# A change to a kernel

A Trainium2 kernel in Tile. Each change is traced through the code before it is run; then its result is given, and at the end why.

## The inputs

From the reference program:

~~~python
kernel_name = 'mk_perceiver_d1_seqx_r2_68bc5c'
~~~

The reference program's inputs, by name, type and shape:

~~~text
x: float32 [8, 64, 512]
ctx_1024: float32 [8, 1601, 512]
L0_xattn_W: float32 [512, 512]
L0_xattn_b: float32 [512]
L0_attn_wq: float32 [512, 1024]
L0_attn_wk: float32 [512, 1024]
L0_attn_wv: float32 [512, 1024]
L0_attn_wo: float32 [1024, 512]
L0_attn_proj: float32 [64, 64]
L0_attn_w1: float32 [512, 2048]
L0_attn_b1: float32 [2048]
L0_attn_w2: float32 [2048, 512]
L0_attn_b2: float32 [512]
L0_attn_g1: float32 [512]
L0_attn_beta1: float32 [512]
L0_attn_g2: float32 [512]
L0_attn_beta2: float32 [512]
L0_ffn_w_router: float32 [512, 8]
L0_ffn_w0: float32 [8, 512, 1024]
L0_ffn_w1: float32 [8, 512, 1024]
L0_ffn_wo: float32 [8, 1024, 512]
~~~

## The kernel

This version passes the check below. Parts that the changes do not touch are left out, as marked.

~~~python
from contextlib import ExitStack
import concourse.bass as bass
import concourse.tile as tile
from concourse import mybir
from concourse.masks import make_identity
from concourse._compat import with_exitstack
F32 = mybir.dt.float32
AF = mybir.ActivationFunctionType
ALU = mybir.AluOpType
AX = mybir.AxisListType
P = 128
B, S, D = 8, 64, 512
LK = 1601
NT = B * S // P
KC = D // P
GK = 512
NG = LK // GK
TAIL = LK - NG * GK - 1
SW = -(-LK // 4)
WIDTHS = [min(SW, LK - SW * g) for g in range(4)]
H, DH = 16, 64
FF = 2048
NE, FE = 8, 1024
NQ = 4
FQ = FE // NQ
R = P // NQ
REST = 3 * R
NI = B * S // P
COLS = 4 * KC + FF // P + KC * NE
HELD = 8
NBIG = 7
LN_EPS = 1e-5
RING = 12
AHEAD = 6
@with_exitstack
def perceiver_kernel(
    ctx: ExitStack,
    tc: tile.TileContext,
    x: bass.AP,
    context: bass.AP,
    context_t: bass.AP,
    context_tail: bass.AP,
    xw: bass.AP,
    xw_t: bass.AP,
    xb: bass.AP,
    wq: bass.AP,
    wk: bass.AP,
    wv: bass.AP,
    wo: bass.AP,
    proj: bass.AP,
    w1: bass.AP,
    w2: bass.AP,
    b2: bass.AP,
    columns: bass.AP,
    e_up: bass.AP,
    e_wo: bass.AP,
    out: bass.AP,
):
    nc = tc.nc
    const = ctx.enter_context(tc.tile_pool(name="const", bufs=1))
    resid = ctx.enter_context(tc.tile_pool(name="resid", bufs=1))
    ring = ctx.enter_context(tc.tile_pool(name="ring", bufs=RING))
    tails = ctx.enter_context(tc.tile_pool(name="tails", bufs=2))
    small = ctx.enter_context(tc.tile_pool(name="small", bufs=2))
    banks = ctx.enter_context(ExitStack())
    ps = banks.enter_context(tc.tile_pool(name="ps", bufs=4, space=bass.MemoryType.PSUM))
    dram = ctx.enter_context(tc.tile_pool(name="dram", bufs=1, space=bass.MemoryType.DRAM))
    mn_dram = dram.tile([B * S, D + NE], F32, name="mn_dram")
    def mm_bank(name):
        return ps.tile([P, 512], F32, tag="mm", name=name)
    def acc_bank(name):
        return ps.tile([P, 512], F32, tag="acc", name=name)
# ... lines 73 to 79 left out
    xs = resid.tile([P, NT, D], F32, name="xs")
    for t in range(0, NT, 2):
        nc.sync.dma_start(xs[:, t : t + 2, :], x[:, t : t + 2, :])
    moe = ctx.enter_context(tc.tile_pool(name="moe", bufs=1))
    mid = ctx.enter_context(ExitStack())
    xinp = mid.enter_context(tc.tile_pool(name="xinp", bufs=1))
    xin = xinp.tile([P, NT, D], F32, name="xin")
    la = mid.enter_context(tc.tile_pool(name="la", bufs=1))
    h_t = la.tile([P, KC, B * S], F32, name="h_t")
    v_sb = la.tile([P, NT, H * DH], F32, name="v_sb")
    xas = ctx.enter_context(ExitStack())
    xa = xas.enter_context(tc.tile_pool(name="xa", bufs=1))
    xa2 = xas.enter_context(tc.tile_pool(name="xa2", bufs=2))
    w_sb = xa.tile([P, KC, D], F32, tag="w", name="w_sb")
    nc.sync.dma_start(w_sb, xw)
    w_t = xa.tile([P, KC, D], F32, name="w_t")
    xb_bc = const.tile([P, D], F32, name="xb_bc")
    col = const.tile([P, COLS], F32, name="col")
    streamed, order, issued = {}, [], [0]
    held, freed = [], set()
    def stream(key, src):
        order.append((key, src))
    def stream_keys(t, g):
        if t < NT:
            for h in range(2):
                src = context_t[2 * t + h, D * SW * g : D * (SW * g + WIDTHS[g])]
                stream(("ctxT", t, g, h), src.rearrange("(p c k) -> p c k", p=P, c=KC))
    def stream_rows(t, g):
        for h in range(2):
            src = context[2 * t + h, g * GK : (g + 1) * GK, :]
            stream(("ctx", t, g, h), src.rearrange("(p c) d -> p c d", c=GK // P))
    stream_keys(0, 0)
    stream("xb", xb.partition_broadcast(P))
    for g in range(1, 4):
        stream_keys(0, g)
    stream("col", columns)
    for g in range(2):
        stream_keys(1, g)
    for t in range(NT):
        stream_rows(t, 0)
        if t == 0:
            stream("xw_t", xw_t)
        stream_keys(t + 1, 2)
        stream_rows(t, 1)
        stream_keys(t + 1, 3)
        stream_rows(t, 2)
        stream(("tail", t), context_tail[t])
        for g in range(2):
            stream_keys(t + 2, g)
        if t == NT - 2:
            for n in range(2):
                stream(("wv", n), wv[n])
    for n in range(2):
        stream(("wq", n), wq[n])
        stream(("wk", n), wk[n])
    for r in range(2):
        stream(("wo", r), wo[r])
    for n in range(FF // 512):
        stream(("w1", n), w1[n])
        stream(("w2", n), w2[n])
    for e in range(NE):
        for q in range(NQ):
            stream(("e_up", e, q), e_up[e, q])
            if q % 2:
                stream(("e_wo", e, q // 2), e_wo[e, q // 2])
    place = {key: i for i, (key, _) in enumerate(order)}
    places_of = {"xb": xb_bc, "col": col, "xw_t": w_t}
    def in_ring(key):
        return key[0] not in places_of and key not in places_of and key[0] != "tail"
    def issue_to(n):
        while issued[0] < min(n, len(order)):
            key, src = order[issued[0]]
            if in_ring(key) and len(held) >= RING:
                if held[0] not in freed:
                    return
                held.pop(0)
            if key in places_of:
                t_ = places_of[key]
                nc.sync.dma_start(t_, src)
            elif key[0] == "tail":
                t_ = tails.tile([P, 2, D], F32, tag="tail", name="_".join(str(k) for k in key))
                nc.sync.dma_start(t_, src)
            else:
                width = WIDTHS[key[2]] if key[0] == "ctxT" else 512
                t_ = ring.tile([P, 4, width], F32, tag="ring", name="_".join(str(k) for k in key))
                nc.sync.dma_start(t_, src)
                held.append(key)
            streamed[key] = t_
            issued[0] += 1
    def done(*keys):
        freed.update(keys)
    def need(*key):
        if key[0] not in ("ctxT", "ctx", "tail", "wv"):
            done(*[k for k in held if place[k] < place[key] - AHEAD + 1])
            issue_to(place[key] + 1 + AHEAD)
        else:
            issue_to(len(order))
        return streamed[key]
    ident = const.tile([P, P], F32, name="ident")
    make_identity(nc, ident)
    eps = const.tile([P, 1], F32, name="eps")
    nc.gpsimd.memset(eps, LN_EPS)
    warm0 = const.tile([P, 1], F32, name="warm0")
    nc.scalar.activation(warm0, eps, AF.Sqrt)
    b2_bc = const.tile([P, D], F32, name="b2_bc")
    g1_c, beta1_c, g2_c, beta2_c = (col[:, i * KC : (i + 1) * KC] for i in range(4))
    b1_c = col[:, 4 * KC : 4 * KC + FF // P]
    router = col[:, 4 * KC + FF // P :].rearrange("p (c e) -> p c e", c=KC)
    proj2 = const.tile([P, DH], F32, name="proj2")
    mask = const.tile([P, S], F32, name="mask")
    nc.gpsimd.memset(mask, 1.0)
    for h in range(2):
        nc.gpsimd.affine_select(
            out=mask[h * S : (h + 1) * S, :],
            in_=mask[h * S : (h + 1) * S, :],
# ... lines 195 to 200 left out
    enum = const.tile([P, NE], F32, name="enum")
    for e in range(NE):
        nc.gpsimd.memset(enum[:, e : e + 1], float(e))
    ones = const.tile([P, P], F32, name="ones")
    nc.gpsimd.memset(ones, 1.0)
    earlier = const.tile([P, P], F32, name="earlier")
    nc.gpsimd.affine_select(
        out=earlier,
        in_=ones,
# ... lines 210 to 215 left out
    slot = const.tile([P, P], F32, name="slot")
    nc.gpsimd.iota(
        slot, pattern=[[1, P]], base=1, channel_multiplier=0, allow_small_or_imprecise_dtypes=True
    )
    slot0 = const.tile([P, P], F32, name="slot0")
    nc.gpsimd.iota(
        slot0, pattern=[[1, P]], base=0, channel_multiplier=0, allow_small_or_imprecise_dtypes=True
    )
    token = const.tile([P, NT], F32, name="token")
    nc.gpsimd.iota(
        token, pattern=[[P, NT]], base=1, channel_multiplier=1, allow_small_or_imprecise_dtypes=True
    )
    spare = const.tile([P, 1], F32, name="spare")
    nc.gpsimd.iota(
        spare, pattern=[[0, 1]], base=B * S, channel_multiplier=1, allow_small_or_imprecise_dtypes=True
    )
    fold = const.tile([P, R], F32, name="fold")
    nc.gpsimd.tensor_tensor(fold, ident[:, 0:R], ident[:, R : 2 * R], ALU.add)
    for q in range(2, NQ):
        nc.gpsimd.tensor_tensor(fold, fold, ident[:, q * R : (q + 1) * R], ALU.add)
    named = const.tile([P, NT, 2], F32, name="named")
    nc.gpsimd.memset(named, 0.0)
    nc.gpsimd.tensor_copy(named[:, :, 0], token)
    number = const.tile([P, NE, NI - 1], F32, name="number")
    nc.gpsimd.iota(
        number,
        pattern=[[NI, NE], [1, NI - 1]],
# ... lines 243 to 246 left out
    which_e = const.tile([P, NE, NI - 1], F32, name="which_e")
    nc.gpsimd.iota(
        which_e,
        pattern=[[1, NE], [0, NI - 1]],
# ... lines 251 to 255 left out
    def evacuate(dst, src):
        turn[0] += 1
        if turn[0] % 2:
            nc.vector.tensor_copy(dst, src)
        else:
            nc.scalar.copy(dst, src)
    def layernorm(dst, src, name):
        mv = small.tile([P, NT, 2], F32, tag="mv", name=f"mv_{name}")
        for t in range(NT):
            st = small.tile([P, 6], F32, tag="st", name=f"st_{name}_{t}")
            nc.vector.bn_stats(st, src[:, t, :])
            nc.vector.bn_aggr(mv[:, t, :], st)
        std = small.tile([P, NT], F32, tag="std", name=f"std_{name}")
        nc.scalar.activation(std, mv[:, :, 1], AF.Sqrt, bias=eps)
        rstd = small.tile([P, NT], F32, tag="rstd", name=f"rstd_{name}")
# ... lines 271 to 275 left out
    def transposed(dst, src, name, scale=None, shift=None):
        for c in range(KC):
            bank = mm_bank(f"tr_{name}_{c}")
            for t in range(NT):
                nc.tensor.transpose(bank[:, t * P : (t + 1) * P], src[:, t, c * P : (c + 1) * P], ident)
            if scale is None:
                evacuate(dst[:, c, :], bank)
            else:
                nc.vector.tensor_scalar(
                    dst[:, c, :], bank, scale[:, c : c + 1], shift[:, c : c + 1], ALU.mult, ALU.add
                )
    def statistics(src, name):
        st = small.tile([P, 6], F32, tag="st", name=f"st_{name}")
        nc.vector.bn_stats(st, src)
        mv = small.tile([P, 2], F32, tag="mv1", name=f"mv_{name}")
        nc.vector.bn_aggr(mv, st)
        std = small.tile([P, 1], F32, tag="std1", name=f"std_{name}")
        nc.scalar.activation(std, mv[:, 1:2], AF.Sqrt, bias=eps)
        return mv, std
    def normalize(dst, src, mv, std, name):
        rstd = small.tile([P, 1], F32, tag="rstd1", name=f"rstd_{name}")
        nc.vector.reciprocal(rstd, std)
        nc.vector.tensor_scalar(dst, src, mv[:, 0:1], rstd, ALU.subtract, ALU.mult)
# ... lines 299 to 303 left out
    def turn_p(t):
        bank = mm_bank(f"tr_p_{t}")
        for c in range(KC):
            nc.tensor.transpose(bank[:, c * P : (c + 1) * P], pn[:, t, c * P : (c + 1) * P], ident)
        nc.scalar.copy(p_t[:, :, t * P : (t + 1) * P], bank.rearrange("p (c q) -> p c q", c=KC))
    pw_t = xa.tile([P, KC, B * S], F32, name="pw_t")
    def pw_half(half, hc):
        cols = slice(half * 2 * P, (half + 1) * 2 * P)
        bank = mm_bank(f"pw_{half}_{hc}")
        for oc in range(KC):
            nc.tensor.matmul(
                bank[:, : 2 * P],
                w_sb[:, oc, hc * P : (hc + 1) * P],
                p_t[:, oc, cols],
                start=(oc == 0),
                stop=(oc == KC - 1),
            )
        nc.scalar.copy(pw_t[:, hc, cols], bank[:, : 2 * P])
# ... lines 322 to 329 left out
    pw_half(0, 3)
    for hc in range(KC):
        pw_half(1, hc)
    pb = xa.tile([P, NT], F32, name="pb")
    for t in range(NT):
        prod = xa2.tile([P, D], F32, tag="tmp", name=f"pb_{t}")
        nc.vector.scalar_tensor_tensor(
            prod, pn[:, t, :], 1.0, xb_bc, ALU.mult, ALU.mult, accum_out=pb[:, t : t + 1]
        )
    nc.gpsimd.memset(v_sb[:, NT - 1, :], 0.0)
    zero = v_sb[:, NT - 1, :]
    table = dram.tile([P, NE * NI, 2], F32, name="table")
    def late_loads():
        nc.sync.dma_start(out[B * S :, :], zero[:, :D])
        nc.sync.dma_start(table.rearrange("p k two -> p (k two)"), zero[:, : NE * NI * 2])
        nc.sync.dma_start(b2_bc, b2.partition_broadcast(P))
        for r in range(2):
            nc.sync.dma_start(proj2[r * DH : (r + 1) * DH, :], proj)
    all_scores, all_rinv, all_et = {}, {}, {}
    def key_group(t, g):
        if t >= NT:
            return
        if g == 0:
            all_scores[t] = xa2.tile([P, LK], F32, tag="scores", name=f"scores_{t}")
        width = WIDTHS[g]
        sc = acc_bank(f"sc_{t}_{g}")
        keys = [need("ctxT", t, g, h) for h in range(2)]
        for c in range(KC):
            for h in range(2):
# ... lines 359 to 366 left out
        nc.scalar.activation(
            all_scores[t][:, g * SW : g * SW + width], sc[:, :width], AF.Identity, bias=pb[:, t : t + 1]
        )
        if g == 3:
            softmax(t)
    def softmax(t):
        scores = all_scores[t]
        negmax = small.tile([P, 1], F32, tag="negmax", name=f"negmax_{t}")
        nc.vector.tensor_reduce(negmax, scores, AX.X, ALU.max, negate=True)
        rowsum = small.tile([P, 1], F32, tag="rowsum", name=f"rowsum_{t}")
        nc.scalar.activation(scores, scores, AF.Exp, bias=negmax, accum_out=rowsum)
        all_rinv[t] = rowsum
    def turn_scores(t):
        scores = all_scores[t]
        rinv = small.tile([P, 1], F32, tag="rinv", name=f"rinv_{t}")
        nc.vector.reciprocal(rinv, all_rinv[t])
        all_rinv[t] = rinv
        e_t = all_et[t] = xa.tile([P, 4 * NG + 1, P], F32, tag="w", name=f"eT_{t}")
        for g in range(NG + 1):
            bank = mm_bank(f"et_{t}_{g}")
            if g < NG:
                for j in range(4):
                    k = g * GK + j * P
                    nc.tensor.transpose(bank[:, j * P : (j + 1) * P], scores[:, k : k + P], ident)
                nc.scalar.copy(e_t[:, 4 * g : 4 * g + 4, :].rearrange("p j q -> p (j q)"), bank)
            else:
                for h in range(2):
                    part = slice(h * S, (h + 1) * S)
                    nc.tensor.matmul(
                        bank[part, :S],
                        scores[part, NG * GK : NG * GK + TAIL],
                        ident[part, part],
                        start=True,
                        stop=True,
                    )
                nc.scalar.copy(e_t[:, 4 * NG, :S], bank[:, :S])
    all_av, all_xo = {}, {}
    def weigh(t, g):
        if g == 0:
            all_av[t] = acc_bank(f"av_{t}")
        av, e_t = all_av[t], all_et[t]
        rows = [need("ctx", t, g, h) for h in range(2)]
        for j in range(4):
            for h in range(2):
                nc.tensor.matmul(
                    av[h * S : (h + 1) * S, :],
                    e_t[:, 4 * g + j, h * S : (h + 1) * S],
                    rows[h][:, j, :],
                    start=(g == 0 and j == 0),
                    stop=False,
                )
        done(*[("ctx", t, g, h) for h in range(2)])
        if g == NG - 1:
            for h in range(2):
                nc.tensor.matmul(
                    av[h * S : (h + 1) * S, :],
                    e_t[h * S : (h + 1) * S, 4 * NG, :S],
                    need("tail", t)[h * S : (h + 1) * S, 0, :],
                    start=False,
                    stop=True,
                )
            av_sb = all_av[t] = xa2.tile([P, D], F32, tag="tmp", name=f"av_sb_{t}")
            nc.vector.scalar_tensor_tensor(
                av_sb, need("tail", t)[:, 1, :], all_scores[t][:, LK - 1 : LK], av, ALU.mult, ALU.add
            )
            nc.vector.tensor_scalar(av_sb, av_sb, all_rinv[t], None, ALU.mult)
    def turn_av(t):
        bank = mm_bank(f"avt_{t}")
        for c in range(KC):
            nc.tensor.transpose(bank[:, c * P : (c + 1) * P], all_av[t][:, c * P : (c + 1) * P], ident)
        av_t = all_av[t] = xa2.tile([P, KC, P], F32, tag="avT", name=f"avT_{t}")
        nc.vector.tensor_copy(av_t.rearrange("p c q -> p (c q)"), bank)
    def attended(t):
        o = all_xo[t] = acc_bank(f"xo_{t}")
        for c in range(KC):
            nc.tensor.matmul(o, all_av[t][:, c, :], w_t[:, c, :], start=(c == 0), stop=(c == KC - 1))
    hns = {}
    def add_and_normalize(t):
        o_sb = xa2.tile([P, D], F32, tag="tmp", name=f"o_sb_{t}")
        nc.vector.tensor_tensor(o_sb, all_xo[t], xb_bc, ALU.add)
        nc.vector.scalar_tensor_tensor(xs[:, t, :], o_sb, 0.0, xs[:, t, :], ALU.max, ALU.add)
        normalize(xin[:, t, :], xs[:, t, :], *statistics(xs[:, t, :], f"xin_{t}"), f"xin_{t}")
        hns[t] = xa2.tile([P, D], F32, tag="tmp", name=f"hn_{t}")
        normalize(hns[t], xin[:, t, :], *statistics(xin[:, t, :], f"h_{t}"), f"h_{t}")
    def turn_h(t):
# ... lines 452 to 454 left out
        for c in range(KC):
            nc.vector.tensor_scalar(
# ... lines 457 to 460 left out
                ALU.mult,
                ALU.add,
            )
    def values(t, n):
        wv_n = need("wv", n)
        bank = mm_bank(f"v_{n}_{t}")
        for c in range(KC):
            nc.tensor.matmul(
                bank, h_t[:, c, t * P : (t + 1) * P], wv_n[:, c, :], start=(c == 0), stop=(c == KC - 1)
            )
        nc.scalar.copy(v_sb[:, t, n * 512 : (n + 1) * 512], bank)
    router_c = const.tile([P, KC, NE], F32, name="router_c")
    def centre_router():
        bank = mm_bank("router_sums")
        for c in range(KC):
            nc.tensor.matmul(bank[:, :NE], ones, router[:, c, :], start=(c == 0), stop=(c == KC - 1))
        nc.vector.scalar_tensor_tensor(
            router_c,
            bank[:, None, :NE].to_broadcast([P, KC, NE]),
            -1.0 / D,
            router,
            ALU.mult,
            ALU.add,
        )
    for g in range(4):
# ... lines 486 to 525 left out
    la1 = las.enter_context(tc.tile_pool(name="la1", bufs=1))
    la2 = las.enter_context(tc.tile_pool(name="la2", bufs=2))
    if True:
        a_t = la1.tile([P, H * DH // P, B * S], F32, name="a_t")
        nj = H * DH // P
        lin, phi, qk_banks, masked, sums = {}, {}, {}, {}, {}
        def linear(j, which):
            w = need(which, j // 4)
            bank = mm_bank(f"{which}_{j}")
            for c in range(KC):
# ... lines 536 to 542 left out
            lin[which, j] = la2.tile([P, B * S], F32, tag=f"lin_{which}", name=f"lin_{which}_{j}")
            nc.scalar.copy(lin[which, j], bank)
        def features(j):
            pr = {which: acc_bank(f"pr_{which}_{j}") for which in ("wq", "wk")}
            for r in range(2):
                rows = slice(r * DH, (r + 1) * DH)
                for which, other in (("wq", r), ("wk", 1 - r)):
                    nc.tensor.matmul(
                        pr[which][other * DH : (other + 1) * DH, :],
                        proj2[rows, :],
                        lin[which, j][rows, :],
                        start=True,
                        stop=True,
                    )
            ex = {}
            for which in pr:
                ex[which] = la2.tile([P, B * S], F32, tag="ex", name=f"ex_{which}_{j}")
                nc.vector.tensor_scalar_min(ex[which], pr[which], 0.0)
                nc.scalar.activation(ex[which], ex[which], AF.Exp)
            for which in pr:
                phi[which, j] = la2.tile([P, B * S], F32, tag=f"phi_{which}", bufs=1, name=f"phi_{which}_{j}")
                nc.vector.scalar_tensor_tensor(phi[which, j], pr[which], 0.0, ex[which], ALU.max, ALU.add)
        def products(j):
            banks_ = [mm_bank(f"qk_{j}_{r}") for r in range(2)]
# ... lines 567 to 578 left out
            for r in range(2):
                m = masked[j, r] = la2.tile([P, NT, S], F32, tag="masked", name=f"masked_{j}_{r}")
# ... lines 581 to 586 left out
        def attend_j(j):
# ... lines 588 to 607 left out
            rden = la2.tile([P, 2, NT * S], F32, tag="rden", bufs=1, name=f"rden_{j}")
# ... lines 609 to 629 left out
        def output(t, js):
            if t not in wo_banks:
                wo_banks[t] = (mm_bank if t < 2 else acc_bank)(f"wo_{t}")
            for j in js:
                nc.tensor.matmul(
                    wo_banks[t],
                    a_t[:, j, t * P : (t + 1) * P],
                    wo_r[j // 4][:, j % 4, :],
                    start=(j == 0),
                    stop=(j == nj - 1),
                )
        features(nj - 1)
        warm2 = small.tile([P, 1], F32, tag="warm2", name="warm2")
# ... lines 643 to 653 left out
        def join(t):
            nc.vector.tensor_tensor(xin[:, t, :], wo_banks[t], xin[:, t, :], ALU.add)
            st = small.tile([P, 6], F32, tag="st", name=f"st_h2_{t}")
            nc.vector.bn_stats(st, xin[:, t, :])
            mv = small.tile([P, 2], F32, tag="mv_h2", name=f"mv_h2_{t}")
            nc.vector.bn_aggr(mv, st)
            std = small.tile([P, 1], F32, tag="std_h2", name=f"std_h2_{t}")
            nc.scalar.activation(std, mv[:, 1:2], AF.Sqrt, bias=eps)
            return mv, std
        def normal(t, mv, std):
            rstd = small.tile([P, 1], F32, tag="rstd1", name=f"rstd_h2_{t}")
            nc.vector.reciprocal(rstd, std)
            nc.vector.tensor_scalar(h2n[:, t, :], xin[:, t, :], mv[:, 0:1], rstd, ALU.subtract, ALU.mult)
# ... lines 667 to 696 left out
    mlp = mid.enter_context(tc.tile_pool(name="mlp", bufs=1))
    mlp2 = mid.enter_context(tc.tile_pool(name="mlp2", bufs=2))
    def hidden(f, tokens):
        w = need("w1", f // 4)
        if f not in hid_banks:
            hid_banks[f] = mm_bank(f"hid_{f}")
        for c in range(KC):
            nc.tensor.matmul(
                hid_banks[f][:, tokens],
                w[:, c, (f % 4) * P : (f % 4 + 1) * P],
                h2_t[:, c, tokens],
                start=(c == 0),
                stop=(c == KC - 1),
            )
# ... lines 711 to 718 left out
    def mlp_out(t, f, hid):
        nc.tensor.matmul(
            acc[t],
            hid[:, t * P : (t + 1) * P],
            need("w2", f // 4)[:, f % 4, :],
            start=(f == 0),
            stop=(f == FF // P - 1),
        )
    hids = []
    nf = FF // P
    for f in range(nf):
        hidden(f, slice(3 * P, 4 * P) if f < 2 else slice(0, 4 * P))
        hid = mlp2.tile([P, B * S], F32, tag="hid", bufs=HELD + 1, name=f"hid_sb_{f}")
# ... lines 732 to 736 left out
    warm = mlp.tile([P, 1], F32, name="warm")
    nc.scalar.activation(warm, eps, AF.Sqrt)
    mn = mlp.tile([P, NT, D + NE], F32, tag="mn", name="mn")
    full = [P, NT, NE]
    rank = moe.tile(full, F32, name="rank")
    spot = moe.tile([P, NT, 2], mybir.dt.uint32, name="spot")
    hot = moe.tile([P, NT, 2, NE], F32, name="hot")
    top = moe.tile([P, NT, NE], F32, name="top")
    chosen = moe.tile([P, NT, 2], F32, name="chosen")
    member = moe.tile(full, F32, name="member")
    members = moe.tile(full, F32, name="members")
    neg_mean = moe.tile([P, 1], F32, name="neg_mean")
    rstds = moe.tile([P, NT], F32, name="rstds")
    HD = D // 2
    def moments(t, st):
        mv = small.tile([P, 2], F32, tag="mv1", name=f"mv_m_{t}")
        nc.vector.bn_aggr(mv, st)
        rstd = rstds[:, t : t + 1]
        nc.scalar.activation(rstd, mv[:, 1:2], AF.Sqrt, bias=eps)
        nc.vector.reciprocal(rstd, rstd)
        return mv, rstd
    def finish(t):
        nc.vector.tensor_tensor(xs[:, t, :], acc[t], xs[:, t, :], ALU.add)
        st = small.tile([P, 6], F32, tag="st", name=f"st_m_{t}")
        nc.vector.bn_stats(st, xs[:, t, :])
        mv, rstd = moments(t, st)
        nc.vector.tensor_scalar(
            mn[:, t, :D], xs[:, t, :], mv[:, 0:1], rstd, ALU.subtract, ALU.mult
        )
        write(t)
    def write(t):
        nc.scalar.dma_start(mn_dram[t * P : (t + 1) * P, :D], mn[:, t, :D])
        nc.gpsimd.dma_start(out[t * P : (t + 1) * P, :], xs[:, t, :])
    def last_chunks(t, part):
        for f in part:
            mlp_out(t, nf - HELD + f, hids[nf - HELD + f])
    m_ts, m_banks, route_banks = {}, {}, {}
    def turn_m(t, chunks=range(KC)):
        bank = m_banks[t, chunks[0]] = mm_bank(f"tr_m_{t}_{chunks[0]}")
        for i, c in enumerate(chunks):
            nc.tensor.transpose(bank[:, i * P : (i + 1) * P], xs[:, t, c * P : (c + 1) * P], ident)
        n = len(chunks)
        m_t = mlp2.tile([P, n, P], F32, tag=f"mT{n}", name=f"m_t_{t}_{chunks[0]}")
        nc.scalar.copy(m_t.rearrange("p c q -> p (c q)"), bank[:, : n * P])
        for i, c in enumerate(chunks):
            m_ts[t, c] = m_t[:, i, :]
    def logits_of(t, chunks=range(KC)):
        if t not in route_banks:
            route_banks[t] = mm_bank(f"router_{t}")
        for c in chunks:
            nc.tensor.matmul(
                route_banks[t][:, :NE], m_ts[t, c], router_c[:, c, :], start=(c == 0), stop=(c == KC - 1)
            )
    wheres = {}
    def choose(t):
        logits = route_banks[t][:, :NE]
        nc.vector.max(out=top[:, t, :], in_=logits)
        where = wheres[t] = small.tile([P, NE], mybir.dt.uint32, tag="where", name=f"where_{t}")
        nc.vector.max_index(out=where, in_max=top[:, t, :], in_values=logits)
        nc.vector.tensor_tensor(
            hot[:, t, :, :],
            enum[:, None, :].to_broadcast([P, 2, NE]),
            where[:, :2, None].to_broadcast([P, 2, NE]),
            ALU.is_equal,
        )
        nc.vector.tensor_tensor(member[:, t, :], hot[:, t, 0, :], hot[:, t, 1, :], ALU.add)
    def count_tile(t):
        nc.vector.tensor_copy(chosen[:, t, :], wheres[t][:, :2])
        if t == 0:
            nc.vector.tensor_copy(members[:, 0, :], member[:, 0, :])
        else:
            nc.vector.tensor_tensor(members[:, t, :], members[:, t - 1, :], member[:, t, :], ALU.add)
    onehots = {}
    rank_banks = {}
    def rank_before(t):
        rank_banks[t] = mm_bank(f"rank_{t}")
        if t > 0:
            nc.tensor.matmul(rank_banks[t][:, :NE], ones, members[:, t - 1, :], start=True, stop=False)
    def rank_tile(t):
        bank = rank_banks[t]
        nc.tensor.matmul(bank[:, :NE], earlier, member[:, t, :], start=(t == 0), stop=True)
        onehots[t] = mlp2.tile([P, P], F32, tag="onehot", bufs=NT, name=f"onehot_{t}")
        nc.vector.tensor_scalar(
            onehots[t], slot0, bank[:, 0:1], member[:, t, 0:1], ALU.is_equal, ALU.mult
        )
        nc.vector.scalar_tensor_tensor(
            rank[:, t, :], bank[:, :NE], 1.0, member[:, t, :], ALU.add, ALU.mult
        )
    rows_done = [0]
    def first_rows(n):
        for i in range(rows_done[0], rows_done[0] + n):
            t, c = divmod(i, KC)
            nc.tensor.matmul(
                first_banks[c // 2][:, (c % 2) * P : (c % 2 + 1) * P],
                mn[:, t, c * P : (c + 1) * P],
                onehots[t],
                start=(t == 0 and c % 2 == 0),
                stop=(t == NT - 1),
                skip_group_check=True,
            )
        rows_done[0] += n
    def tabulate(t):
        r = small.tile([P, 2], F32, tag="r", name=f"r_{t}")
        for k in range(2):
            mine = small.tile([P, NE], F32, tag="which", name=f"mine_{t}_{k}")
# ... lines 842 to 844 left out
        over = small.tile([P, 2], F32, tag="over", name=f"over_{t}")
# ... lines 846 to 848 left out
        at = small.tile([P, 2], F32, tag="at", name=f"at_{t}")
# ... lines 850 to 882 left out
    def half_chunks(h, part):
        for f in part:
            f += nf - HELD
            nc.tensor.matmul(
                second_bank[:, :HD] if h else acc[t][:, :HD],
                hids[f][:, t * P : (t + 1) * P],
                need("w2", f // 4)[:, f % 4, halves[h]],
                start=(h == 1 and f == nf - HELD),
                stop=(f == nf - 1),
            )
    st = small.tile([P, 2, 6], F32, tag="st2", name="st_m_last")
# ... lines 894 to 928 left out
    xg_t0 = [moe.tile([P, 2, P], F32, name=f"xgT_first_{h}") for h in range(2)]
    for h, copy in enumerate([nc.scalar.copy, nc.vector.tensor_copy]):
        copy(xg_t0[h].rearrange("p c q -> p (c q)"), first_banks[h][:, : 2 * P])
    count = moe.tile([P, NE], F32, name="count")
# ... lines 933 to 936 left out
    e2 = moe.tile([P, NT], F32, name="e2")
# ... lines 938 to 940 left out
    r1 = moe.tile([P, NT], F32, name="r1")
# ... lines 942 to 946 left out
    hot2g = moe.tile(full, F32, name="hot2g")
# ... lines 948 to 950 left out
    late = moe.tile([P, NE, NI, 2], F32, name="late")
# ... lines 952 to 956 left out
    pse = ctx.enter_context(tc.tile_pool(name="pse", bufs=1, space=bass.MemoryType.PSUM))
    moe2 = ctx.enter_context(tc.tile_pool(name="moe2", bufs=2))
    if True:
        def side_bank(side, name):
            return pse.tile([P, 512], F32, tag=f"mm{side}", bufs=3 - side, name=name)
        def y_bank(side, name):
            return pse.tile([P, 512], F32, tag=f"y{side}", name=name)
        slots, fetched, turned = {}, {}, {}
        def places(who, n, kind):
            src = moe2.tile([P, n], mybir.dt.uint32, tag=f"src_{kind}", name=f"src_{kind}")
            nc.vector.tensor_scalar(src, who, 1.0, 0.0, ALU.subtract, ALU.max)
            none = moe2.tile([P, n], F32, tag=f"none_{kind}", name=f"none_{kind}")
            nc.vector.tensor_scalar(none, who, 0.0, None, ALU.is_equal)
            dst = moe2.tile([P, n], mybir.dt.uint32, tag=f"dst_{kind}", name=f"dst_{kind}")
            nc.vector.scalar_tensor_tensor(dst, none, spare, src, ALU.mult, ALU.add)
            return src, dst
        def fetch(key, n=P, tag="xg", bufs=4):
            tag = tag if n == P else "xg_part"
            xg = moe2.tile([P, D + NE], F32, tag=tag, bufs=bufs, name=f"xg_{key[0]}_{key[1]}")
# ... lines 976 to 986 left out
        def turn_tile(key, n=P):
# ... lines 988 to 995 left out
            xg_t = moe2.tile(
# ... lines 997 to 1004 left out
        def gated(side, bank, name):
            act = moe2.tile([P, FQ], F32, tag=f"act{side}", name=f"act_{name}")
            nc.scalar.activation(act, bank[:, :FQ], AF.Silu)
            hid = moe2.tile([P, FQ], F32, tag=f"mid{side}", name=f"mid_{name}")
            nc.vector.tensor_tensor(hid, bank[:, FQ:], act, ALU.mult)
            return hid
        def hidden_t(side, hid, name):
            bank = side_bank(side, f"ht_{name}")
            for j in range(2):
                nc.tensor.transpose(bank[:, j * P : (j + 1) * P], hid[:, j * P : (j + 1) * P], ident)
            h_t = moe2.tile([P, 2, P], F32, tag=f"hidT{side}", name=f"hidT_{name}")
            evacuate(h_t.rearrange("p j q -> p (j q)"), bank[:, : 2 * P])
            return h_t
        def add_rows(key, y, n, side):
            _, dst, gate = slots[key]
            y_sb = moe2.tile([P, D], F32, tag=f"ysb{side}", bufs=2 - side, name=f"y_sb_{key[0]}_{key[1]}")
# ... lines 1021 to 1030 left out
        def whole_tile(key, up_of, down_of, between=lambda k: None):
            nm = f"{key[0]}_{key[1]}"
            xg_t = turned[key]
            def up(q):
                bank = side_bank(0, f"up_{nm}_{q}")
                for c in range(KC):
                    nc.tensor.matmul(
                        bank, xg_t[c], up_of[q][:, c, :], start=(c == 0), stop=(c == KC - 1)
                    )
                return gated(0, bank, f"{nm}_{q}")
            def down(q, h_t):
                w = down_of[q // 2]
                for j in range(2):
                    nc.tensor.matmul(
                        y, h_t[:, j, :], w[:, 2 * (q % 2) + j, :], start=(q + j == 0), stop=(q + j == NQ)
                    )
# ... lines 1047 to 1063 left out
        def group(e, up_of, down_of):
# ... lines 1065 to 1069 left out
            for h in range(2):
# ... lines 1071 to 1080 left out
                act = moe2.tile([P, P], F32, tag="act1", name=f"act_{nm}_{h}")
                nc.scalar.activation(act, bank[:, :P], AF.Silu)
                hid.append(moe2.tile([P, P], F32, tag="mid1", name=f"mid_{nm}_{h}"))
                nc.vector.tensor_tensor(hid[h], bank[:, P : 2 * P], act, ALU.mult)
            h_t = {}
            def turn(j):
                bank = side_bank(1, f"ht_{nm}_1") if j else y_bank(1, f"ht_{nm}_0")
                nc.tensor.transpose(bank[:, :P], hid[j], ident)
                h_t[j] = moe2.tile([P, P], F32, tag="hidT1", name=f"hidT_{nm}_{j}")
                (nc.scalar.copy if j else nc.vector.tensor_copy)(h_t[j], bank[:, :P])
            sums = {}
            def down(j, n):
                if j == 0:
                    sums[n] = y_bank(1, f"yq_{nm}_1") if n else side_bank(1, f"yq_{nm}_0")
                for q in range(NQ):
                    nc.tensor.matmul(
                        sums[n][q * R : (q + 1) * R, : D // 2],
                        h_t[j][:, q * R : (q + 1) * R],
                        down_of[q // 2][:, 2 * (q % 2) + j, n * D // 2 : (n + 1) * D // 2],
                        start=(j == 0),
                        stop=(j == 1),
                    )
# ... lines 1103 to 1107 left out
            for n in range(2):
                down(1, n)
                parts.append(moe2.tile([P, D // 2], F32, tag="parts", name=f"parts_{nm}_{n}"))
# ... lines 1111 to 1117 left out
        def three_groups(e, up_of, down_of):
# ... lines 1119 to 1125 left out
            xg_t3 = moe2.tile([P, KC, REST], F32, tag="xgT_three", bufs=1, name=f"xgT3_{nm}")
# ... lines 1127 to 1141 left out
            def turn(g):
                bank = y_bank(1, f"ht_{nm}_{g}")
                for j in range(2):
                    nc.tensor.transpose(bank[:, j * P : (j + 1) * P], hid[g][:, j * P : (j + 1) * P], ident)
                h_t[g] = moe2.tile([P, 2, P], F32, tag="hidT3", name=f"hidT_{nm}_{g}")
                nc.vector.tensor_copy(h_t[g].rearrange("p j q -> p (j q)"), bank[:, : 2 * P])
            def down(g):
# ... lines 1149 to 1158 left out
                parts[g] = moe2.tile([P, D], F32, tag="parts3", name=f"parts_{nm}_{g}")
                nc.scalar.copy(parts[g], bank)
            def folded(g):
                nc.tensor.matmul(y[g * R : (g + 1) * R, :], fold, parts[g], start=True, stop=True)
# ... lines 1163 to 1176 left out
        if True:
            def late_places():
                src, dst = places(late[:, :, :, 0].rearrange("p e i -> p (e i)"), NE * NI, "late")
                for e in range(NE):
                    for i in range(2):
                        k = NI * e + i
                        slots[e, i] = (src[:, k : k + 1], dst[:, k : k + 1])
            few = moe.tile([P, NE], F32, name="few")
            more = moe.tile([P, NE, NI - 1], F32, name="more")
            nc.vector.tensor_scalar(more[:, :, 0], count, float(P + REST), None, ALU.is_gt)
            nc.vector.tensor_scalar(few, count, float(P), 2.0, ALU.is_gt, ALU.mult)
            over = moe.tile([P, NE], F32, name="over_few")
# ... lines 1189 to 1191 left out
            few_i = moe.tile([1, NE], mybir.dt.int32, name="few_i")
            nc.vector.tensor_copy(few_i, few[0:1, :])
            counted = "sums of comparisons of the experts' counts of tokens"
            def load_few():
                _, values = nc.values_load_multi_w_load_instructions(
                    few_i, min_val=0, max_val=2, skip_runtime_bounds_check_because=counted
                )
                return values
            nmore = NE * (NI - 1)
            flat = "p e i -> p (e i)"
            control = moe.tile([1, 2 + 2 * NBIG], mybir.dt.int32, name="control")
            def list_big(k):
                if k == 0:
# ... lines 1205 to 1207 left out
                    while step < nmore:
                        new = moe.tile([P, nmore], F32, name=f"sums_{step}")
# ... lines 1210 to 1216 left out
                    last = moe.tile([1, 1], F32, name="last")
# ... lines 1218 to 1220 left out
                else:
                    by_big = [P, NBIG, nmore]
                    picked = moe.tile(by_big, F32, name="picked")
# ... lines 1224 to 1232 left out
                    numbers = moe.tile([P, 2 * NBIG], F32, name="numbers")
                    for v, values in enumerate([number, which_e]):
                        found = moe.tile(by_big, F32, name=f"found_{v}")
# ... lines 1236 to 1238 left out
                        nc.vector.tensor_reduce(
                            numbers[:, v * NBIG : (v + 1) * NBIG], found, AX.X, ALU.add
                        )
                    nc.vector.tensor_copy(control[:, 1 : 1 + 2 * NBIG], numbers[0:1, :])
# ... lines 1243 to 1267 left out
            def read_big(j):
                pairs = moe2.tile([P, 2], F32, tag=f"pairs_{j > 0}", name=f"pairs_{j}")
                nc.sync.dma_start(pairs, table[:, bass.ds(listed["spots"][j], 1), :].rearrange("p o two -> p (o two)"))
                return pairs
            def fetch_big(j, pairs):
                slots["big", j] = places(pairs[:, 0:1], 1, f"big_{j > 0}")
                fetch(("big", j), P, f"xg_big_{j > 0}", 1)
            def gate_big(j):
                mine = moe2.tile([P, NE], F32, tag=f"mine_{j > 0}", name=f"mine_big_{j}")
                gate = moe2.tile([P, 1], F32, tag=f"gate_{j > 0}", name=f"gate_big_{j}")
# ... lines 1278 to 1288 left out
            def big_tile(j):
                key = ("big", j)
                tiles = {}
                for kind, parts in zip(("up", "wo"), last_weights):
                    tiles.update({(kind, i): part for i, part in enumerate(parts)})
                e = bass.ds(listed["experts"][j], 1)
                for q in range(NQ):
                    nc.sync.dma_start(tiles["up", q], e_up[e, q].rearrange("o p c n -> p (o c) n"))
# ... lines 1297 to 1308 left out
            few_of = []
            every = sorted(ordered | {mybir.EngineType.SP}, key=str)
            def few_tokens(e, up_of, down_of):
                with tc.If(few_of[e] == 1, label=f"three_{e}"):
                    three_groups(e, up_of, down_of)
                with tc.If(few_of[e] == 2):
                    group(e, up_of, down_of)
            def hint_ahead(e):
                with tc.block():
                    tc.mark_branch_hint_location("last_branches" if e == NE - 2 else f"three_{e}", "LikelyTaken", engines=every)
            def all_big(j):
                with tc.If(listed["big"] > j, label=f"big_{j}"):
                    if j + 1 < NBIG:
                        tc.mark_branch_hint_location(f"big_{j + 1}", "LikelyTaken", engines=every)
                    big_tile(j)
                    if j + 1 < NBIG:
                        all_big(j + 1)
            turned[0, 0] = [xg_t0[c // 2][:, c % 2, :] for c in range(KC)]
            for e in range(NE):
                def between(k, e=e):
# ... lines 1329 to 1340 left out
                    if e == 1 and k < 2:
                        list_big(k)
                up_of = [need("e_up", e, q) for q in range(NQ)]
                down_of = [need("e_wo", e, n) for n in range(2)]
                if e == NE - 1:
                    with tc.If(listed["any"] > 0, label="last_branches"):
# ... lines 1347 to 1364 left out
_INS = [
    "x",
    "ctx_1024",
    "ctx_T",
    "ctx_tail",
    "L0_xattn_W",
    "L0_xattn_W_T",
    "L0_xattn_b",
    "L0_attn_wq",
# ... lines 1374 to 1384 left out
_OUTS = [((B * S + P, D), "float32")]
def kernel(**inputs):
    import numpy as _np
    import concourse.bacc as _bacc
    import concourse.tile as _tile
    from concourse import mybir as _mybir
    from concourse.bass_utils import run_bass_kernel_spmd as _run
    nc = _bacc.Bacc("TRN2", target_bir_lowering=False, num_devices=1)
    order = _np.arange(NG * GK).reshape(NG, P, GK // P).transpose(0, 2, 1).reshape(-1)
    order = _np.concatenate([order, _np.arange(NG * GK, LK)])
    by_key = _np.asarray(inputs["ctx_1024"])[:, order, :]
    parts = []
    for g, width in enumerate(WIDTHS):
        part = by_key[:, SW * g : SW * g + width, :].reshape(B, width, KC, P)
        parts.append(part.transpose(0, 3, 2, 1).reshape(B, -1))
    inputs = dict(inputs)
    inputs["ctx_T"] = _np.concatenate(parts, axis=1)
    up = [
        _np.asarray(inputs[f"L0_ffn_w{i}"]).reshape(NE, KC, P, NQ, FQ).transpose(0, 3, 2, 1, 4)
        for i in range(2)
    ]
    inputs["L0_ffn_up"] = _np.concatenate(up, axis=-1)
    cols = [_np.asarray(inputs[f"L0_attn_{n}"]).reshape(-1, P).T for n in ("g1", "beta1", "g2", "beta2", "b1")]
    routed = _np.asarray(inputs["L0_ffn_w_router"]).reshape(KC, P, NE).transpose(1, 0, 2).reshape(P, -1)
    inputs["columns"] = _np.concatenate(cols + [routed], axis=1)
    by_head = _np.asarray(inputs["L0_attn_wk"]).reshape(D, H // 2, 2, DH)
    inputs["L0_attn_wk"] = by_head[:, :, ::-1, :].reshape(D, H * DH)
    inputs["L0_xattn_W_T"] = _np.asarray(inputs["L0_xattn_W"]).T
    tail = _np.asarray(inputs["ctx_1024"])[:, NG * GK :, :]
    last = _np.broadcast_to(tail[:, TAIL:, :], (B, TAIL, D))
    inputs["ctx_tail"] = _np.stack([tail[:, :TAIL, :], last], axis=2).reshape(NT, P, 2, D)
    inputs["x"] = _np.asarray(inputs["x"]).reshape(NT, P, D).transpose(1, 0, 2)
    def by_rows(w):
        w = _np.asarray(w)
        return w.reshape(-1, 4, P, w.shape[-1]).transpose(0, 2, 1, 3)
    def by_cols(w):
        return _np.asarray(w).reshape(KC, P, -1, 512).transpose(2, 1, 0, 3)
    for name in ("L0_xattn_W", "L0_xattn_W_T"):
        inputs[name] = by_rows(inputs[name])[0]
    for name in ("L0_attn_wq", "L0_attn_wk", "L0_attn_wv", "L0_attn_w1"):
        inputs[name] = by_cols(inputs[name])
    for name in ("L0_attn_wo", "L0_attn_w2"):
        inputs[name] = by_rows(inputs[name])
    inputs["L0_ffn_wo"] = by_rows(_np.asarray(inputs["L0_ffn_wo"]).reshape(NE * FE, D)).reshape(NE, 2, P, 4, D)
    arrays, args = {}, []
    for name in _INS:
        a = _np.ascontiguousarray(inputs[name])
        arrays[f"in_{name}_dram"] = a
        args.append(
            nc.dram_tensor(f"in_{name}_dram", a.shape, _mybir.dt.from_np(a.dtype), kind="ExternalInput").ap()
        )
    for i, (shape, dtype) in enumerate(_OUTS):
        dt = _mybir.dt.from_np(_np.dtype(dtype))
        args.append(nc.dram_tensor(f"out_{i}_dram", shape, dt, kind="ExternalOutput").ap())
    with _tile.TileContext(nc) as tc:
        perceiver_kernel(tc, *args)
    r = _run(nc, [arrays], core_ids=[0])
    return r.results[0]["out_0_dram"][: B * S].reshape(B, S, D)
~~~

## The check

Each version is built for the chip and then run in the instruction-level simulator with its race detector on. The run must end, and the outputs must be finite and agree with the reference within bounds. A version can fail by a data race, a semaphore race, a deadlock, NaN or inf, wrong values, a read of memory that it has not written, or a refusal by the build. The simulator fills memory that was never written with NaN and refuses most reads of bytes that still belong to an earlier tile. Tile gives a tile its slot at its first write; tiles of one tag take their slots in the order in which the code first writes them, while other ready work may be reordered; a deadlock over slots is found when the kernel is built.

## Change 1, to the kernel above

~~~diff
--- before.py
+++ after.py
@@ -40,6 +40,7 @@
     context: bass.AP,
     context_t: bass.AP,
     context_tail: bass.AP,
+    context_last: bass.AP,
     xw: bass.AP,
     xw_t: bass.AP,
     xb: bass.AP,
@@ -94,6 +95,8 @@
     nc.sync.dma_start(w_sb, xw)
     w_t = xa.tile([P, KC, D], F32, name="w_t")
     xb_bc = const.tile([P, D], F32, name="xb_bc")
+    last_in = xa.tile([P, NT, D], F32, name="last_in")
+    nc.gpsimd.memset(last_in, 0.0)
     col = const.tile([P, COLS], F32, name="col")
     streamed, order, issued = {}, [], [0]
     held, freed = [], set()
@@ -109,9 +112,10 @@
             src = context[2 * t + h, g * GK : (g + 1) * GK, :]
             stream(("ctx", t, g, h), src.rearrange("(p c) d -> p c d", c=GK // P))
     stream_keys(0, 0)
-    stream("xb", xb.partition_broadcast(P))
+    stream("xb", xb.partition_broadcast(1))
     for g in range(1, 4):
         stream_keys(0, g)
+    stream("last", context_last)
     stream("col", columns)
     for g in range(2):
         stream_keys(1, g)
@@ -143,7 +147,7 @@
             if q % 2:
                 stream(("e_wo", e, q // 2), e_wo[e, q // 2])
     place = {key: i for i, (key, _) in enumerate(order)}
-    places_of = {"xb": xb_bc, "col": col, "xw_t": w_t}
+    places_of = {"xb": xb_bc[0:1, :], "col": col, "xw_t": w_t, "last": last_in[0:P:32, :, :]}
     def in_ring(key):
         return key[0] not in places_of and key not in places_of and key[0] != "tail"
     def issue_to(n):
@@ -157,7 +161,7 @@
                 t_ = places_of[key]
                 nc.sync.dma_start(t_, src)
             elif key[0] == "tail":
-                t_ = tails.tile([P, 2, D], F32, tag="tail", name="_".join(str(k) for k in key))
+                t_ = tails.tile([P, D], F32, tag="tail", name="_".join(str(k) for k in key))
                 nc.sync.dma_start(t_, src)
             else:
                 width = WIDTHS[key[2]] if key[0] == "ctxT" else 512
@@ -405,6 +409,9 @@
         if g == 0:
             all_av[t] = acc_bank(f"av_{t}")
         av, e_t = all_av[t], all_et[t]
+        if g == NG - 1:
+            last_bc = xa2.tile([P, D], F32, tag="tmp", name=f"last_bc_{t}")
+            nc.vector.stream_shuffle(last_bc, last_in[:, t, :], [0] * 32)
         rows = [need("ctx", t, g, h) for h in range(2)]
         for j in range(4):
             for h in range(2):
@@ -421,13 +428,13 @@
                 nc.tensor.matmul(
                     av[h * S : (h + 1) * S, :],
                     e_t[h * S : (h + 1) * S, 4 * NG, :S],
-                    need("tail", t)[h * S : (h + 1) * S, 0, :],
+                    need("tail", t)[h * S : (h + 1) * S, :],
                     start=False,
                     stop=True,
                 )
             av_sb = all_av[t] = xa2.tile([P, D], F32, tag="tmp", name=f"av_sb_{t}")
             nc.vector.scalar_tensor_tensor(
-                av_sb, need("tail", t)[:, 1, :], all_scores[t][:, LK - 1 : LK], av, ALU.mult, ALU.add
+                av_sb, last_bc, all_scores[t][:, LK - 1 : LK], av, ALU.mult, ALU.add
             )
             nc.vector.tensor_scalar(av_sb, av_sb, all_rinv[t], None, ALU.mult)
     def turn_av(t):
@@ -1367,6 +1374,7 @@
     "ctx_1024",
     "ctx_T",
     "ctx_tail",
+    "ctx_last",
     "L0_xattn_W",
     "L0_xattn_W_T",
     "L0_xattn_b",
@@ -1411,8 +1419,8 @@
     inputs["L0_attn_wk"] = by_head[:, :, ::-1, :].reshape(D, H * DH)
     inputs["L0_xattn_W_T"] = _np.asarray(inputs["L0_xattn_W"]).T
     tail = _np.asarray(inputs["ctx_1024"])[:, NG * GK :, :]
-    last = _np.broadcast_to(tail[:, TAIL:, :], (B, TAIL, D))
-    inputs["ctx_tail"] = _np.stack([tail[:, :TAIL, :], last], axis=2).reshape(NT, P, 2, D)
+    inputs["ctx_tail"] = tail[:, :TAIL, :].reshape(NT, P, D)
+    inputs["ctx_last"] = tail[:, TAIL, :].reshape(NT, 2, D).repeat(2, axis=1).transpose(1, 0, 2)
     inputs["x"] = _np.asarray(inputs["x"]).reshape(NT, P, D).transpose(1, 0, 2)
     def by_rows(w):
         w = _np.asarray(w)
~~~

### Trace

1. The diff, hunk by hunk.
 - Signature: a new argument `context_last` after `context_tail`.
 - Allocation: `last_in`, [128, 4, 512] F32 in pool `xa` (bufs=1), with a gpsimd memset to 0.0.
 - Stream list: the source of `"xb"` becomes `xb.partition_broadcast(1)`; a new entry `"last"` goes between the t=0 key groups and `"col"`.
 - `places_of`: `"xb"` now points at `xb_bc[0:1, :]`; `"last"` points at `last_in[0:P:32, :, :]`.
 - Tail tile: from [P, 2, D] to [P, D], tag `tail`, bufs=2.
 - `weigh`, g == 2: a new `last_bc` [P, D] in `xa2` tag `tmp` (bufs=2), written by `stream_shuffle` with mask `[0] * 32`.
 - `weigh`: the tail matmul operand loses its index 0; the final `scalar_tensor_tensor` reads `last_bc` in place of `need("tail", t)[:, 1, :]`.
 - Host: `ctx_last` joins `_INS`; `ctx_tail` holds only the 64 rows per batch; `ctx_last` is built by repeat and transpose.

2. Argument order. The signature has `context_tail, context_last, xw`; `_INS` has `"ctx_tail", "ctx_last", "L0_xattn_W"`. The arguments are appended in `_INS` order, so each lands on its own name.

3. Host shapes. TAIL = 1601 - 3*512 - 1 = 64. `tail` is (8, 65, 512). `tail[:, :TAIL, :]` is (8, 64, 512), reshaped to (4, 128, 512): row h*64+k of tile t is key k of batch 2t+h. The matmul reads partitions `h * S : (h + 1) * S`, the same 64 rows as formerly selected with middle index 0. `tail[:, TAIL, :]` is (8, 512), then (4, 2, 512), repeated to (4, 4, 512) with second index order b0, b0, b1, b1, then transposed to (quadrant, t, D). Quadrants 0 and 1 hold batch 2t, quadrants 2 and 3 batch 2t+1, which matches partitions 0-63 and 64-127.

4. The `"last"` DMA. The destination `last_in[0:P:32, :, :]` has partitions 0, 32, 64, 96 and 4*512 elements each; the source is [4, 4, 512]. Is a partition step of 32 allowed? The one-row step that the Trainium skill gives binds compute engines; for a DMA it says the partition comes from dim 0, and dim 0 is where this step is. The memset covers all of `last_in`, so both writes touch partitions 0, 32, 64 and 96, and Tile orders memset before DMA. `issue_to` sees `"last"` in `places_of`, so it enters no ring slot.

5. Stream shuffle. Mask `[0] * 32` gives every partition of each 32-partition group the group's partition 0. Input is `last_in[:, t, :]`, output a [128, 512] tile, both SBUF, both starting at partition 0. For t=0, partitions 0-31 get row 0 and 32-63 get row 32, both batch 0; 64-127 get batch 1. For t=3 they get batches 6 and 7. The values equal the old `last` broadcast. The Vector engine's later reader, `scalar_tensor_tensor`, is a same-engine read after write, and Tile inserts its waits.

6. The PSUM rule for that reader: its inputs are `last_bc` (SBUF), a [P,1] scalar and `av` (PSUM). One tensor input from PSUM, as permitted.

7. Slots of tag `tmp`, bufs=2. The printed first writes per t are now `last_bc_t`, `av_sb_t`, `o_sb_t`, `hn_t`; formerly three, now four. `pb_0..3` come first and each is released at once, since only its accumulator is used. Within one t, `o_sb_t` reuses the slot of `last_bc_t`, whose last reader precedes; `hn_t` reuses that of `av_sb_t`, released by `turn_av`. For the next t, `last_bc_{t+1}` takes the slot of `o_sb_t`, and `av_sb_{t+1}` waits for the readers of `hn_t` in `turn_h`. Whether `turn_h(t)` precedes `weigh(t+1, 2)` is set by the call order in lines 486 to 525, left out, so this stays undecided.

8. Space. `last_in` adds 4*512*4 = 8192 bytes per partition; the two `tail` slots shrink by 2048 each, 4096 in all. The net is +4096 bytes while `xa` is open; the total cannot be formed from the printed lines.

9. `"xb"`. The source is now one row, [1, 512], and the destination `xb_bc[0:1, :]` is [1, 512]; the shapes agree and the DMA is legal. It writes partition 0 of `xb_bc` only. Who writes partitions 1 to 127? `xb_bc = const.tile([P, D], F32, name="xb_bc")` is an allocation, not a write. The diff adds a shuffle for `last_in` and none for `xb_bc`; it adds no matmul by `ones`, no gpsimd broadcast and no memset to it. The unprinted lines are unchanged from a version in which the DMA filled all 128 rows itself.

10. Readers of `xb_bc`. The first is the `pb` loop: `prod, pn[:, t, :], 1.0, xb_bc, ALU.mult, ALU.mult, accum_out=pb[:, t : t + 1]`. It reads all 128 partitions. At t=0, partition 0 gets a proper sum; partitions 1 to 127 multiply by bytes never written. Could these bytes belong to an earlier tile? `const` is the first pool opened, with bufs=1, and `xb_bc` has its own name and slot, so nothing printed held them before. They are the fill value, NaN. Then `pb` for 127 rows is NaN.

11. Does the NaN travel? `key_group` adds `bias=pb[:, t : t + 1]` to each score through Identity; `negmax`, `Exp` and `rowsum` follow, so the rows become NaN. The later `nc.vector.tensor_tensor(o_sb, all_xo[t], xb_bc, ALU.add)` reads the same rows. No compare or select stands between, and `xs` takes the result on its way to `out`.

12. Ordering of the read against the DMA: Tile records the write to `xb_bc[0:1, :]` and the overlapping read, so the read waits for it; nothing races. Only the coverage is short.

13. Weighing. The short fill of `xb_bc` is certain on every schedule and is met in the first `pb` instruction, well before `weigh` and the new `tmp` order. The `tmp` question rests on lines not shown and ranks lower. The bytes are unwritten rather than another tile's, and their fill is NaN, so NaN on the way is the expected report, with an unwritten-read report the nearest alternative. The forecast is a failure by NaN.

Verdict before the run: it produces NaN or inf (chance of passing: 4 in 100).

### Result

The version read memory that it had not written, or went out of bounds.

~~~text
RuntimeError: Attempt to read data for sbuf tensor xb_bc_102 (id: 12) accessed memory that's partially uninitialized
~~~

## Trying a fix

Step 9 found this fault: `xb_bc` in the message is the tile it names, and "partially uninitialized" fits 1 row of 128 written. `xb_bc_102` and id 12 only identify that tile. Four quadrant rows plus a shuffle fill all 128 partitions while keeping the load small.

~~~diff
--- before.py
+++ after.py
@@ -113,5 +113,5 @@
             stream(("ctx", t, g, h), src.rearrange("(p c) d -> p c d", c=GK // P))
     stream_keys(0, 0)
-    stream("xb", xb.partition_broadcast(1))
+    stream("xb", xb.partition_broadcast(4))
     for g in range(1, 4):
         stream_keys(0, g)
@@ -148,5 +148,5 @@
                 stream(("e_wo", e, q // 2), e_wo[e, q // 2])
     place = {key: i for i, (key, _) in enumerate(order)}
-    places_of = {"xb": xb_bc[0:1, :], "col": col, "xw_t": w_t, "last": last_in[0:P:32, :, :]}
+    places_of = {"xb": xb_bc, "col": col, "xw_t": w_t, "last": last_in[0:P:32, :, :]}
     def in_ring(key):
         return key[0] not in places_of and key not in places_of and key[0] != "tail"
@@ -158,5 +158,11 @@
                     return
                 held.pop(0)
-            if key in places_of:
+            if key == "xb":
+                xb_in = xa2.tile([P, D], F32, tag="tmp", name="xb_in")
+                nc.gpsimd.memset(xb_in, 0.0)
+                nc.sync.dma_start(xb_in[0:P:32, :], src)
+                t_ = xb_bc
+                nc.vector.stream_shuffle(t_, xb_in, [0] * 32)
+            elif key in places_of:
                 t_ = places_of[key]
                 nc.sync.dma_start(t_, src)
~~~

The DMA fills partitions 0, 32, 64 and 96 of `xb_in`, and the shuffle writes all 128 rows of `xb_bc` before `pb` reads them. The staging tile shares tag `tmp`, so it adds no bytes, and its last reader follows at once. The remaining risks are a left-out first call of `issue_to` and the new `last_bc` path, which the first fault may have hidden. Both are taken to weigh little. Chance of passing: 85 in 100.

The patched version passed the check.

The run confirms that the shuffle fills `xb_bc` before its readers, and that the `last_bc` path hides no second fault the check finds; the patched version was not run on a chip. The patch cures the fault. It gives up the one-row load: four copies of the row are read, still fewer than 128, and the DMA now waits for a memset. The hunks were tested together, so none is proven alone.

## Why change 1 failed

The deciding rule is that every byte a Vector engine instruction such as `scalar_tensor_tensor` reads must have been written, on every partition of its operand. It comes from the check and its message. The message names the tensor but not the reader; the first `pb` instruction is likely, being the first printed reader. Before the change, `xb.partition_broadcast(P)` protected these lines.

A chip (not run) would be harmed, by the code: `nc.vector.tensor_tensor(o_sb, all_xo[t], xb_bc, ALU.add)` would add leftover bytes on 127 partitions of every tile. In `pb` alone a finite leftover would largely cancel, since it shifts a whole row of scores before the softmax.

The trace in hindsight. Steps 9 and 10 decided the case; the predicted symptom was not the one reported. Step 13 is false in "NaN on the way is the expected report": the simulator refused the read itself, so the NaN in `pb` at the end of step 10 and its spread in step 11 were never reached. Step 11 is also false in "No compare or select stands between": `nc.vector.scalar_tensor_tensor(xs[:, t, :], o_sb, 0.0, xs[:, t, :], ALU.max, ALU.add)` puts a maximum with 0.0 between `o_sb` and `xs`. The numbers recount correctly: 65 tail rows, 8192 bytes added, 4096 saved, net 4096.

Step 7 rested on left-out call order. The patched version keeps `last_bc` in tag `tmp`, puts `xb_in` there as well, and passes, so that order brings no deadlock. It also keeps the stride-32 destination of step 4 and the separate `last_in` tile, so the space of step 8 suffices, though its total is still not known from the printed lines.

To carry over. When a change narrows a load to fewer partitions, check that something writes the others before the first instruction that reads them. If the simulator tracks unwritten bytes, expect, for most reads, the refusal at that read before any NaN spreads.
